# A change to a kernel

A Trainium2 kernel in raw Bass. Each change is traced through the code before it is run; then its result is given, and at the end why.

## The inputs

The reference program's inputs, by name, type and shape:

~~~text
x: float32 [64, 64, 256]
cond_1024: float32 [64, 256]
L0_cond_weight: float32 [512, 512]
L0_cond_bias: float32 [512]
L1_cond_gate_w: float32 [768, 4]
L1_cond_gate_b: float32 [4]
L1_cond_time_w: float32 [256, 8]
L1_cond_time_b: float32 [8]
L1_cond_ew1: float32 [4, 256, 1024]
L1_cond_eb1: float32 [4, 1024]
L1_cond_ew2: float32 [4, 1024, 256]
L1_cond_eb2: float32 [4, 256]
L1_cond_sw1: float32 [256, 1024]
L1_cond_sb1: float32 [1024]
L1_cond_sw2: float32 [1024, 256]
L1_cond_sb2: float32 [256]
~~~

## The kernel

This version passes the check below. Parts that the changes do not touch are left out, as marked.

~~~python
from contextlib import ExitStack
import concourse.bass as bass
from concourse import mybir
F32 = mybir.dt.float32
F32R = mybir.dt.float32r
BF16 = mybir.dt.bfloat16
I32 = mybir.dt.int32
ALU = mybir.AluOpType
ACT = mybir.ActivationFunctionType
AX_X = mybir.AxisListType.X
P = 128
B = 64
T = 64
D = 256
K = D // P
E = 4
HID = 1024
NCH = HID // P
GT = 8
NG = T // GT
NS = NG + 1
QT = 4
SLOTS = 8
WIDE = 12
LAST = 10
HEAD = T // 3
PROP = T - 2 * HEAD
EARLY = [0, 5, 10]
# ... lines 29 to 35 stand in the diff
WCOLS = K * HID
RING = 3
ORDER = [E, 0, 3, 1, 2]
RUNS = [(0, 1, T, T), (0, 2, 2 * HEAD, PROP), (HEAD, 1, T, T - HEAD), (0, 1, T, T)]
TOKS = [n * length for _, n, _, length in RUNS]
# ... lines 41 to 58 stand in the diff
C_FIRST = [2, 3, 0, 1]
FIRST_PIECES = [0, 2, 4, 1, 3, 5, 6, 7]
PIECE_AT = {3: [0], 4: [1], 5: [2, 3], 6: [4], 7: [5], GT: [6], GT + 1: [7]}
PUT_OFF = [[], [], [], [0, 1], [2, 3], [4, 5], [6, 7], [8, 9], [10, 11], [12, 13], [14, 15], [16, 17],
           [18, 20], [19, 21], [22], [23]]
# ... lines 64 to 78 stand in the diff
S_B1, S_B2, S_GW, S_TW, S_GB, S_TB, S_B0 = 0, 40, 50, 74, 90, 94, 102
S_END = 106
def cond_resid_kernel(nc, x, w0, w_exp, small, consts, out):
    ctx = ExitStack()
    with ctx:
        def sb(name, shape, dt=F32):
            return ctx.enter_context(nc.sbuf_tensor(name, shape, dt))
# ... lines 86 to 90 left out
        x_hl = sb("x_hl", [P, 2, K, T, B], F32R)
        w_buf = [sb(f"w_buf{i}", [P, 2, 2 * WCOLS], F32R) for i in range(2)]
        shared_buf = sb("shared_buf", [P, 4096], F32R)
        xg = shared_buf[:].rearrange("p (i s k n) -> p i s k n", i=2, s=2, k=K)
# ... lines 95 to 99 left out
        pick = y_all[0:B, 0:NSLOT]
# ... lines 101 to 111 left out
        h_r = sb("h_r", [P, K, B])
        h_b = sb("h_b", [P, 3, K, B], BF16)
        seg = sb("seg", [P, 3, K, B])
        con = sb("con", [P, C_END])
        turn = sb("turn", [P, 2])
        gs = sb("gs", [P, 96])
        w_col, w_bias = gs[:, 0:LAST], gs[:, LAST:2 * LAST]
# ... lines 119 to 130 stand in the diff
        yp = [zy[:, 4 + k] for k in range(K)]
        gp, lists = zy[:, 0], zy[:, 1]
        y_rest = zy[:, 0]
        y_last = [zy[:, 2 + k] for k in range(K)]
        mod_f = gs[0:B, 0:8]
        logit = gs[0:B, 8:12]
        nmax = gs[0:B, 12:13]
        ex = gs[0:B, 13:17]
        esum = gs[0:B, 17:18]
        score = gs[0:B, 18:22]
        rank4 = gs[0:B, 22:38].rearrange("p (e j) -> p e j", j=E)
        tie4 = gs[0:B, 65:81].rearrange("p (e j) -> p e j", j=E)
        rank = gs[0:B, 38:42]
# ... lines 144 to 151 stand in the diff
        gslot2 = gs[0:B, 91:92]
        cut3 = gs[0:B, 92:92 + len(CUT_AT)]
        cmp_w = slot_w[0:B, :]
# ... lines 155 to 163 left out
        piece_hi, piece_done = sem("piece_hi"), sem("piece_done")
# ... lines 165 to 169 left out
        l1_done, l2_done, part_done, y_read = sem("l1_done"), sem("l2_done"), sem("part_done"), sem("y_read")
# ... lines 171 to 173 left out
        sel_done, pos_mm, starts_done, pick_done, list_mm, batches_done = (
            sem(n) for n in ("sel_done", "pos_mm", "starts_done", "pick_done", "list_mm", "batches_done"))
        pick_w_done, weight_mm = sem("pick_w_done"), sem("weight_mm")
        dve_math = sem("dve_math")
# ... lines 178 to 180 left out
        NP = 2 * WCOLS // PIECE
        def w_of(i):
            return w_buf[i % 2]
        def kept(part, j, n):
            return w_of(E + 1)[:, part, j * KEEP:j * KEEP + n]
        def chunk_of(j, n, keep):
            if keep:
                return kept(0, j, n), kept(1, j, n)
            return g_hi[:, j % 2, 0:n], g_lo[:, j % 2, 0:n]
        def raw_of(j, n, keep):
# ... lines 191 to 199 stand in the diff
            if isinstance(q, int) and q in (0, NS - 1):
                return slice(0, QT) if q == 0 else slice(T - QT, T)
            return bass.ds(q * GT - QT, GT)
# ... lines 203 to 213 left out
        def tokens_of(t, e, b):
            first, n, step, length = RUNS[e]
            v = t[..., first:first + n * length, bass.ds(b, 1)]
            if len(v.shape) == 5:
                v = v.rearrange("p s k (i t) b -> p (s k) i (t b)", i=n)
            else:
                v = v.rearrange("p k (i t) b -> p k i (t b)", i=n)
            return bass.AP(v.tensor, v.offset, [list(v.ap[0]), list(v.ap[1]), [step * B, n], [B, length]])
        def half_of(t, par, b):
            v = t[..., bass.ds(par * PROP_AT, PROP), bass.ds(b, 1)]
            if len(v.shape) == 5:
# ... lines 225 to 231 stand in the diff
            return bass.AP(v.tensor, v.offset, [list(v.ap[0]), list(v.ap[1]), [TOKS[MASKED_EXPERT], WIDE]])
        block = ctx.enter_context(nc.Block())
        @block.sync
        def _(sp):
# ... lines 236 to 239 left out
            for n in range(len(ORDER) * NP):
                if n == RING:
# ... lines 242 to 245 left out
                    sp.dma_start(con[:], consts).then_inc(s_con, 16)
                if n >= RING:
                    sp.wait_ge(piece_done, n - RING + 1)
                sp.dma_start(stage[:, n % RING], w_exp[ORDER[n // NP], :, piece_at(n)]).then_inc(piece_in[n % RING], 16)
# ... lines 250 to 256 left out
        def _(pool):
            def x_low(s):
                pool.tensor_tensor(x_hl[:, 1, :, bass.ds(s, 1), :], acc[:, :, bass.ds(s, 1), :],
                                   x_hl[:, 0, :, bass.ds(s, 1), :].bitcast(F32), ALU.subtract).then_inc(xs_done, 1)
            def split_x(s, own):
                pool.tensor_copy(x_hl[:, 0, :, bass.ds(s, 1), :], acc[:, :, bass.ds(s, 1), :]).then_inc(xs_hi, 1)
                pool.wait_ge(xs_hi, own)
                x_low(s)
            def add_h(s, i, late=False):
# ... lines 266 to 272 left out
                pool.tensor_tensor(lo, a, hi.bitcast(F32), ALU.subtract).then_inc(x1_done, 1)
# ... lines 274 to 325 left out
            for c in range(T - QT, NS * NCH):
# ... lines 327 to 331 left out
                if c >= T - QT + 2:
                    pool.wait_ge(l2_done, c - 1)
                pool.wait_ge(ghi_done, c + 1)
# ... lines 335 to 341 stand in the diff
                pool.wait_ge(gather_done, r + 1)
                pool.tensor_tensor(turn[:, 1:2], turn[:, 0:1], turn[:, 0:1], ALU.mult)
                for s in range(PER[q]):
                    dst = xg[:, bass.ds(r % 2, 1), :, :, slot_cols(q, s)]
                    if q == SPLIT and s == WIDE - 1:
                        last = pool.tensor_copy(dst.rearrange("p i s k n -> p (i s k) n"),
                                                half_of(x_hl, (r - sv[q]) % 2, bs[s]))
                    else:
# ... lines 350 to 358 stand in the diff
                            gather(r, q)
                    else:
# ... lines 361 to 368 left out
        def _(act):
            def seed(buf, done):
                act.activation(zy[:, 2 * buf:2 * buf + 2].rearrange("p a (m n) -> p (a m) n", m=K),
                               bias_z.unsqueeze(2).to_broadcast([P, 2 * K, QT * B]), ACT.Copy).then_inc(done, 1)
            def seed_next(a):
                act.activation(zb[:, 0, a, :, 2:QT].rearrange("p m t b -> p m (t b)"),
                               bias_z[:, a * K:(a + 1) * K].unsqueeze(2).to_broadcast([P, K, (QT - 2) * B]), ACT.Copy).then_inc(seeded_next, 1)
            def seed_half(buf, a, done):
                act.activation(zy[:, 2 * buf + a].rearrange("p (m n) -> p m n", m=K),
                               bias_z[:, a * K:(a + 1) * K].unsqueeze(2).to_broadcast([P, K, QT * B]), ACT.Copy).then_inc(done, 1)
# ... lines 379 to 387 left out
            def gelu_chunk(g, j, e, n, very_first=False, keep=False):
                c = g * NCH + j
                act.wait_ge(l1_done, c + 1)
                if not very_first:
                    act.wait_ge(glo_done, c - 3 if keep and j >= 2 else c - 1)
                act.activation(raw_of(j, n, keep), hp[j % 2][:, 0:n], ACT.Gelu_apprx_tanh,
                               bias=par[:, S_B1 + e * NCH + j:S_B1 + e * NCH + j + 1]).then_inc(gelu_done, 1)
                act.wait_ge(gelu_done, c + 1)
                if keep:
                    act.wait_ge(l2_done, c - NCH + 1)
                elif not very_first:
                    act.wait_ge(l2_done, c - 1)
                act.activation(chunk_of(j, n, keep)[0], raw_of(j, n, keep), ACT.Copy).then_inc(ghi_done, 1)
            def x_high(t):
                act.activation(x_hl[:, 0, :, t, :], acc[:, :, t, :], ACT.Copy).then_inc(xa_hi, 1)
            def piece_high(n):
                act.wait_ge(piece_in[n % RING], 16 * (n // RING + 1))
                act.activation(w_of(n // NP)[:, 0, piece_at(n)], stage[:, n % RING], ACT.Copy).then_inc(piece_hi, 1)
# ... lines 406 to 423 left out
            for i in range(GT):
# ... lines 425 to 430 left out
                if i == 1:
                    act.wait_ge(s_x4, 16)
                    act.activation(x_hl[:, 0, :, QT:GT], acc[:, :, QT:GT], ACT.Copy).then_inc(x4_hi, 1)
# ... lines 434 to 440 left out
                if i:
                    act.wait_ge(x1_sum, i)
                    act.activation(x_hl[:, 0, :, i - 1, :], acc[:, :, i - 1, :], ACT.Copy).then_inc(x1a_hi, 1)
# ... lines 444 to 462 left out
            with act.Fori(3, NG) as g:
                for i in range(GT):
                    q, j = chunk_at(g, i)
                    tanh(g * GT + i, i, i // QT)
                    gelu_chunk(q, j, E, width(q))
            for c in range(T - QT, NS * NCH):
                if c == T - QT + 1:
# ... lines 470 to 481 stand in the diff
                        with act.Else():
                            for j in range(NCH):
                                gelu_chunk(r + NS, j, e, n)
# ... lines 485 to 507 stand in the diff
        def _(dve):
            count = [0]
            def link(ins):
                count[0] += 1
                ins.then_inc(dve_math, 1)
                dve.wait_ge(dve_math, count[0])
            def split_lo(g, j, n, keep=False):
# ... lines 515 to 517 left out
                dve.tensor_tensor(lo, raw_of(j, n, keep), hi.bitcast(F32), ALU.subtract).then_inc(glo_done, 1)
            def piece_low(n):
                w = w_of(n // NP)
                dve.wait_ge(piece_hi, n + 1)
                dve.tensor_tensor(w[:, 1, piece_at(n)], stage[:, n % RING], w[:, 0, piece_at(n)].bitcast(F32),
                                  ALU.subtract).then_inc(piece_done, 1)
            def split_state(s, h):
                dve.wait_ge(h1_done, s + 2)
                dve.wait_ge(h_done, s + 2)
                dve.tensor_tensor(h_b[:, 1], h, h_b[:, 0], ALU.subtract).then_inc(h2_done, 1)
                dve.tensor_tensor(h_r[:], h, h_b[:, 0], ALU.subtract).then_inc(hr_done, 1)
                dve.wait_ge(hr_done, s + 2)
                dve.wait_ge(h2_done, s + 2)
                dve.tensor_tensor(h_b[:, 2], h_r[:], h_b[:, 1], ALU.subtract).then_inc(h3_done, 1)
            def cell(s, i, first=False):
                dve.wait_ge(tanh_c, s + 1)
                dve.wait_ge(h_done, s + 1)
                dve.tensor_tensor(d_t[:], h_f[:, i % 2], uc[:, 1], ALU.subtract).then_inc(d_done, 1)
                dve.wait_ge(d_done, s + 1)
                dve.wait_ge(tanh_done, s + 1)
                dve.scalar_tensor_tensor(out=d_t[:], in0=uc[:, 0], scalar=1.0, in1=d_t[:],
                                         op0=ALU.add, op1=ALU.mult).then_inc(q_done, 1)
                dve.wait_ge(q_done, s + 1)
                dve.scalar_tensor_tensor(out=h_b[:, 0], in0=d_t[:], scalar=0.5, in1=uc[:, 1],
                                         op0=ALU.mult, op1=ALU.add).then_inc(h1_done, 1)
                if not first:
                    dve.wait_ge(x1_sum, s - 1)
                dve.scalar_tensor_tensor(out=h_f[:, 1 - i % 2], in0=d_t[:], scalar=0.5, in1=uc[:, 1],
                                         op0=ALU.mult, op1=ALU.add).then_inc(h_done, 1)
                split_state(s, h_f[:, 1 - i % 2])
            def shared_out(g, y):
                dve.wait_ge(l2_done, (g + 1) * NCH)
                dve.wait_ge(x1_done, T if isinstance(g, int) and g == NS - 1 else g * GT + QT)
                for k in range(K):
                    a = acc[:, k, steps_of(g), :].rearrange("p t b -> p (t b)")
                    last = dve.scalar_tensor_tensor(out=a, in0=y[k][:, 0:width(g)], scalar=par[:, S_B2 + E * K + k:S_B2 + E * K + k + 1],
# ... lines 554 to 618 left out
            def gate_means():
# ... lines 620 to 625 left out
                dve.tensor_scalar(agg[:, 1:3], agg[:, 1:3], 1.0 / (HEAD + PROP), None, ALU.mult).then_inc(agg_done, 1)
            def gate_logits():
# ... lines 628 to 632 left out
                dve.tensor_scalar(nmax, nmax, -1.0, None, ALU.mult).then_inc(nmax_done, 1)
            def gate_choice():
# ... lines 635 to 648 left out
                link(dve.tensor_tensor(wsel, sel, score, ALU.mult))
                link(dve.tensor_reduce(den, wsel, AX_X, ALU.add))
                link(dve.tensor_scalar(den, den, 1e-8, None, ALU.add))
                link(dve.reciprocal(den, den))
# ... lines 653 to 682 stand in the diff
                                                  op0=ALU.is_equal, op1=ALU.add))
                dve.scalar_tensor_tensor(out=pick, in0=iota, scalar=gslot2, in1=pick,
                                         op0=ALU.is_equal, op1=ALU.add).then_inc(pick_done, 1)
            def gate_weights():
                link(dve.tensor_scalar(pick_w, iota, gslot[:, 0:1], wsel[:, 0:1], ALU.is_equal, ALU.mult))
# ... lines 688 to 704 stand in the diff
                    dve.wait_ge(glo_done, c)
                    split_lo(c // NCH, c % NCH, width(c // NCH))
            dve.wait_ge(s_con, 16)
            iota = con[0:B, C_IOTA:C_IOTA + NSLOT]
# ... lines 709 to 712 left out
            dve.wait_ge(list_mm, 1)
            parity = con[0:1, C_IOTA:C_IOTA + 2].unsqueeze(1).to_broadcast([1, NSLOT // 2, 2])
            dve.tensor_tensor(slot_b[0:1, WIDE:WIDE + NSLOT].rearrange("p (a n) -> p a n", n=2),
                              lists[0:1, 0:NSLOT].rearrange("p (a n) -> p a n", n=2), parity, ALU.max).then_inc(batches_done, 1)
            dve.wait_ge(batches_done, 1)
# ... lines 718 to 726 stand in the diff
                    out=y_w[:, k, a * n:b * n].rearrange("p (s n) -> p s n", n=n),
                    in0=bank[:, a * n:b * n].rearrange("p (s n) -> p s n", n=n),
                    scalar=par[:, S_B2 + e * K + k:S_B2 + e * K + k + 1],
# ... lines 730 to 739 stand in the diff
                    ws = slot_w[:, bass.ds(r * WIDE, per)].unsqueeze(2).to_broadcast([P, per, n])
                    for k in range(K):
                        b2 = par[:, S_B2 + e * K + k:S_B2 + e * K + k + 1]
                        last = dve.scalar_tensor_tensor(
                            out=y_w[:, k, 0:per * n].rearrange("p (s n) -> p s n", n=n),
                            in0=y_bank(r)[k][:, 0:per * n].rearrange("p (s n) -> p s n", n=n),
                            scalar=b2, in1=ws, op0=ALU.add, op1=ALU.mult)
                        if q == SPLIT:
                            last = dve.scalar_tensor_tensor(
# ... lines 749 to 751 left out
                        last.then_inc(yw_done, k + 1)
                dve.wait_ge(yw_done, (r + 1) * len(PHASES))
                if q == SPLIT:
                    keep = con[:, C_MASK:C_END][:, bass.ds((r - sv[q]) % 2, WIDE)]
                    dve.tensor_tensor(masked_steps(y_w), masked_steps(y_w), keep.unsqueeze(1).to_broadcast([P, K, WIDE]),
                                      ALU.mult).then_inc(y_read, 1)
# ... lines 758 to 761 left out
            def batches(at, n):
                return nc.values_load_multi_w_load_instructions(slot_b[0:1, bass.ds(at, n)], engines=(mybir.EngineType.DVE,), min_val=0, max_val=B - 1,
# ... lines 764 to 770 stand in the diff
                        dve.wait_ge(y_read, r + NS)
                    order_add(r * WIDE + 1, s)
                    src = y_w[:, :, slot_cols(q, s)]
                    if q == SPLIT and s == WIDE - 1:
                        dst = half_of(acc, (group - sv[q]) % 2, b)
                    else:
                        dst = tokens_of(acc, e, b)
# ... lines 778 to 787 stand in the diff
                dve.tensor_scalar(w_bias, w_col, par[:, S_B2 + e * K + 1:S_B2 + e * K + 2], None, ALU.mult).then_inc(w_ready, 1)
                for i, (k, a, b) in enumerate(PHASES):
                    if i == 0:
                        dve.wait_ge(part_done, (r + NS) * 2 + 1)
                        weigh_phase(r, q, i)
                        dve.wait_ge(yw_done, r * len(PHASES) + 1)
                    for s in range(a, b):
# ... lines 795 to 798 left out
                        dst = tokens_of(acc[:, k:k + 1], e, bs[s])
                        src = y_w[:, k:k + 1, s * n:(s + 1) * n].rearrange("p k (a n) -> p k a n", a=RUNS[e][1])
                        dve.tensor_tensor(dst, dst, src, ALU.add).then_inc(add_done, 1 if s < LAST - 1 else WIDE - s)
                    if b == LAST:
                        dve.wait_ge(add_done, (r + 2 + k) * WIDE + 1)
# ... lines 804 to 809 left out
            dve.sem_inc(add_done, WIDE + 1)
            split_lo(NS, 1, n0)
# ... lines 812 to 821 stand in the diff
                            split_lo(r + NS, j, n, keep)
                            if slots_at(q, PER[q], j - 2):
                                add_slots(r, q, slots_at(q, PER[q], j - 2))
# ... lines 825 to 853 stand in the diff
                return pe.matmul(out_, lhsT=lhsT, rhs=rhs, start=start, stop=stop, skip_group_check=True)
            def x_part(s, buf, m):
# ... lines 856 to 868 left out
            def x_direct(s, m):
                z = first_z(m // 2) if s == 0 else zb[:, 0, m // 2, :, s:s + 2]
                for k in range(K):
                    last = mm(z[:, m % 2].rearrange("p t b -> p (t b)"), raw_w0[:, k, m * P:(m + 1) * P],
                              acc[:, k, s:s + 2].rearrange("p t b -> p (t b)"), False, k == K - 1)
                return last
            def first_step():
# ... lines 876 to 883 left out
                for m in C_FIRST:
                    last = x_direct(0, m)
                    if m == 2 * K - 1:
                        last.then_inc(c_done, 1)
                last.then_inc(z_done, 1)
            def h_part(s, i, buf):
                for a, ready in enumerate((h1_done, h2_done, h3_done)):
                    pe.wait_ge(ready, s + 1)
                    for m in C_FIRST:
                        o = z_of(s, i, buf, m // 2)[:, m % 2]
                        for k in range(K):
                            for b in range(3 - a):
                                last = mm(o, wh[:, b, k, m * P:(m + 1) * P], h_b[:, a, k], False, a == 2)
# ... lines 897 to 899 left out
            def layer1(g, j, w, src, n, very_first=False):
# ... lines 901 to 903 left out
                for k in range(K):
# ... lines 905 to 908 left out
                    last = mm(hp[j % 2][:, 0:n], w[:, 0, o:o + P], lo, False, k == K - 1)
                last.then_inc(l1_done, 1)
            def layer2(g, j, w, y, n):
# ... lines 912 to 918 left out
                for m in range(K):
                    o = WCOLS + j * D + m * P
                    last = mm(y[m][:, 0:n], w[:, 0, o:o + P], g_lo[:, j % 2, 0:n], False, j == NCH - 1)
# ... lines 922 to 940 left out
            for i, bank in enumerate([hp[0], hp[1], zy[:, 4], zy[:, 5], zy[:, 0], zy[:, 1]] + [zy[:, 2], zy[:, 3]] * 5):
                last = mm(bank[:, 0:512], none[:, 0:P], none[:, 0:512], True, True)
                if i in (1, 5, 15):
                    last.then_inc(opened, 1)
            def steps(g, last_group=False):
                head = g if isinstance(g, int) and g < 2 else None
                for i in range(GT):
# ... lines 948 to 950 left out
                    else:
# ... lines 952 to 954 left out
                        if head == 0 and i == 1:
                            pe.wait_ge(silu_done, 1)
                            for k in range(K):
                                last = mm(yp[0][0:B, 0:2 * E], silu[:, k * B:(k + 1) * B], par[:, S_TW + 2 * E * k:S_TW + 2 * E * (k + 1)],
# ... lines 959 to 969 left out
                    elif head == 0 and i == 1:
                        pe.wait_ge(seeded_next, 2)
                        for m in range(K):
                            last = x_direct(2, m)
                        last.then_inc(raw_read, 1)
# ... lines 975 to 993 left out
                    if head == 0:
                        if i == QT + 1:
                            pe.wait_ge(x1_done, QT)
                            pe.wait_ge(piece_done, 2)
# ... lines 998 to 1004 left out
                    if head == 0 and i == QT + 2:
                        pe.wait_ge(piece_done, 3)
                    if head == 1 and i in (2, 4):
                        pe.wait_ge(piece_done, 7 if i == 2 else NP)
                    if i < QT + 2:
                        layer2(g - 1, i + 2, w_of(0), y0, width(g - 1))
                    else:
                        if i == QT + 2 and head != 0:
                            pe.wait_ge(y_read, g)
                        layer2(g, i - QT - 2, w_of(0), y0, width(g))
            steps(0)
            steps(1)
# ... lines 1017 to 1023 stand in the diff
                    pe.wait_ge(x1_done, T)
                layer1(q, c % NCH, w_of(0), group_src(q), width(q))
                if j in BOUNDS_AT:
                    sv += group_bounds(pe, BOUNDS_AT[j])
                if j == POS_AT:
                    pe.wait_ge(sel_done, 1)
                    mm(gp[:, 2 * E:3 * E], ones_f[0:B], sel, True, True)
                    mm(gp[0:B, E:2 * E], con[0:B, C_TRI:C_TRI + B], sel, False, True).then_inc(pos_mm, 1)
                q = (c - 2) // NCH
                layer2(q, (c - 2) % NCH, w_of(0), y_last if q == NS - 1 else y0, width(q))
                if j == 0:
                    pe.wait_ge(agg_done, 1)
                    for i in range(3):
                        for k in range(K):
                            a = i * K + k
                            last = mm(gp[0:B, 0:E], agg[:, i, k], par[:, S_GW + E * a:S_GW + E * (a + 1)],
                                      a == 0, a == 3 * K - 1)
# ... lines 1041 to 1047 stand in the diff
                if n2:
                    pe.wait_ge(piece_done, i * NP + NP // 2)
                    pe.wait_ge(gather_done, r2 + 2)
                for j in range(2):
                    if n2:
                        layer1(r2 + NS, j, w2, src_of(r2, n2), n2)
                    layer2(r + NS, NCH - 2 + j, w, y, n)
            def turnover_halves(r, i, n, w, y, more):
                if more:
                    pe.wait_ge(piece_done, i * NP + NP // 2)
                    pe.wait_ge(gather_done, r + 3)
                for j in range(2):
                    if more:
                        layer1(r + 1 + NS, j, w, src_of(r + 1, n), n)
                    if j == 1:
                        phase_hi(1, 0, w, y, n)
                        phase_hi(1, 1, w, y, n)
                    pe.wait_ge(ghi_done, (r + NS) * NCH + NCH - 1 + j)
                    phase_hi(0, NCH - 2 + j, w, y, n)
                for j in range(NCH - LOW_LAG, NCH):
                    pe.wait_ge(glo_done, (r + NS) * NCH + j + 1)
                    last = phase_lo(0, j, w, y, n)
                last.then_inc(part_done, 1)
                for j in range(NCH):
                    if j >= 2:
                        phase_hi(1, j, w, y, n)
                    last = phase_lo(1, j, w, y, n)
                last.then_inc(part_done, 1)
                pe.wait_ge(y_read, r + NS)
                for j in range(NCH):
                    phase_hi(2, j, w, y, n)
                    phase_lo(2, j, w, y, n).then_inc(l2_done, 1)
            n0 = COLS[0]
# ... lines 1081 to 1097 stand in the diff
                            phase_hi(0, j - 2, w, y, n)
                            if j >= LOW_LAG:
# ... lines 1100 to 1114 stand in the diff
    from concourse.bass_utils import run_bass_kernel_spmd
    def rows(a, n):
        a = np.asarray(a)
        return np.ascontiguousarray(a.reshape(n, P, -1).transpose(1, 0, 2).reshape(P, -1))
    g = {k: np.asarray(v) for k, v in inputs.items()}
# ... lines 1120 to 1129 left out
    both = np.concatenate([routed, E + routed])
    small = np.concatenate([
        b1, b2, rows(g[pre + "gate_w"][:, routed], 3 * K), rows(g[pre + "time_w"][:, both], K),
        np.broadcast_to(g[pre + "gate_b"][routed], (P, E)), np.broadcast_to(g[pre + "time_b"][both], (P, 2 * E)),
        rows(g["L0_cond_bias"], 2 * K), cond.reshape(P, K * B)], axis=1)
# ... lines 1135 to 1148 stand in the diff
        a = np.ascontiguousarray(a)
        arrays[f"in_{name}"] = a
# ... lines 1151 to 1156 left out
~~~

## The check

Each version is built for the chip and then run in the instruction-level simulator with its race detector on. The run must end, and the outputs must be finite and agree with the reference within bounds. A version can fail by a data race, a semaphore race, a deadlock, NaN or inf, wrong values, a read of memory that it has not written, or a refusal by the build. The simulator fills memory that was never written with NaN and refuses most reads of bytes that still belong to an earlier tile.

## Change 1, to the kernel above

~~~diff
--- before.py
+++ after.py
@@ -29,7 +29,7 @@
 IN_RANGE = "a slot holds the number of the one batch that took it, or 0 or 1"
 PHASES = [(0, 0, LAST), (1, 0, 6), (1, 6, LAST)]
 LOW_LAG = 3
-MAXG = (2 * B + (SLOTS - 1) * E) // SLOTS
+MAXG = (2 * B + (SLOTS - 1) * E + 3) // SLOTS
 NSLOT = MAXG * WIDE
 PIECE = 512
 KEEP = 448
@@ -41,18 +41,35 @@
 MASKED_EXPERT, MASKED_STEP = 1, HEAD
 PROP_AT = 2 * HEAD
 assert PROP == HEAD + 1
-SPLIT = 2
-assert ORDER[SPLIT + 1] == MASKED_EXPERT
-PER = [SLOTS, SLOTS, WIDE, LAST]
+RUN_OF = [0, 0, 3, 1, 2]
+WEIGHTS_OF = [1, 1, 2, 3, 4]
+LOADS = [2, None, 3, 4, None]
+NQ = len(RUN_OF)
+END = NQ - 1
+SHORT = 5
+SPLIT, SPLIT_E = 3, 2
+assert RUN_OF[SPLIT] == ORDER[SPLIT_E + 1] == MASKED_EXPERT
+PER = [SLOTS, SHORT, SLOTS, WIDE, LAST]
 PAIR = 2 * WIDE - 1
-COLS = [TOKS[e] * p - (PROP if q == SPLIT else 0) for q, (e, p) in enumerate(zip(ORDER[1:], PER))]
+COLS = [TOKS[e] * p - (PROP if q == SPLIT else 0) for q, (e, p) in enumerate(zip(RUN_OF, PER))]
 MANY = 4096
-GROUP_AT = [[j * p for j in range(SLOTS)] for p in PER]
-GROUP_AT[SPLIT] = [j // 2 * PAIR + j % 2 * (WIDE - 1) for j in range(SLOTS)]
-JUMP_AT = [[j * p for j in range(1, SLOTS)] for p in PER]
-JUMP_AT[SPLIT] = [j * PAIR for j in range(1, SLOTS)]
-JUMP = [WIDE - p for p in PER]
-JUMP[SPLIT] = 1
+LESS = SLOTS - SHORT
+FEWEST = 3
+NC, NJ = 7, 8
+def over(values, n):
+    return [v for v in values if v < B] + [MANY] * (n - sum(v < B for v in values))
+GROUP_AT = [over([SLOTS * j - LESS * a for j in range(FEWEST + a // 3, B)], NC) for a in (1, 2, 3)]
+GROUP_AT += [over([SLOTS * j for j in range(1, B)], NC),
+             over([(j // 2 * PAIR + j % 2 * (WIDE - 1)) for j in range(1, B)], NC),
+             over([LAST * j for j in range(1, B)], NC)]
+NCNT = len(GROUP_AT)
+FIRST_RUN = [[-1, 1, 1, 0, 0, 0, FEWEST + 1 - LESS], [1, 0, 0, 0, 0, 0, FEWEST], [1, 0, 0, 1, 0, 0, FEWEST + 1],
+             [1, 0, 0, 1, 1, 0, FEWEST + 2], [1, 0, 0, 1, 1, 1, FEWEST + 3]]
+START_OF = [[0] * (NCNT + 1), *FIRST_RUN[1:4], FIRST_RUN[0], FIRST_RUN[4]]
+COL_OF = [0, 4, 1, 2, 3, 5]
+JUMP_AT = [[SLOTS * j for j in range(1, NJ + 1)], over([SLOTS * j for j in range(1, B)], NJ),
+           over([PAIR * j for j in range(1, B)], NJ), over([LAST * j for j in range(1, B)], NJ)]
+JUMP = [WIDE - SLOTS, WIDE - SLOTS, 1, WIDE - LAST]
 CUT_AT = [j * PAIR + WIDE - 1 for j in range(3)]
 assert CUT_AT[-1] + PAIR >= B and COLS[SPLIT] <= 512
 POS_AT, LIST_AT = 2, 5
@@ -64,15 +81,15 @@
 X_PARTS = [[0, 1], [2], [3], []]
 X_HIGH_AT = {1: [GT, GT + 1], 2: [GT + 2, GT + 3]}
 DVE_LOW = {6: 2, 7: 5, 8: SLOTS}
-BOUNDS_AT = {9: (0, 1), 10: (2, 3), 11: (4,)}
+BOUNDS_AT = {9: (1, 2), 10: (3, 4), 11: (5,)}
 C_TRI = 0
 C_IOTA = C_TRI + B
 C_BIDX = C_IOTA + NSLOT
-C_EIGHTS = C_BIDX + 32
-C_TIE = C_EIGHTS + E * SLOTS
+C_EIGHTS = C_BIDX + 1
+C_TIE = C_EIGHTS + NCNT * NC
 C_CUM = C_TIE + E * E
-C_JUMP = C_CUM + (E + 1) * E
-C_BY = C_JUMP + E * (SLOTS - 1)
+C_JUMP = C_CUM + (NQ + 1) * (NCNT + 1)
+C_BY = C_JUMP + E * NJ
 C_CUT = C_BY + E
 C_MASK = C_CUT + len(CUT_AT)
 C_END = C_MASK + WIDE + 1
@@ -119,12 +136,13 @@
         bias_z = gs[:, 82:82 + 2 * K]
         silu = con[:, 0:K * B]
         rest = g_f
-        cmp8 = h_r[:, 0, 0:E * SLOTS].rearrange("p (e s) -> p e s", e=E)
+        cmp_c = h_r[:, 0, 0:NCNT * NC].rearrange("p (e s) -> p e s", s=NC)
+        cmp_j = h_r[0:B, 0, 0:E * NJ].rearrange("p (e s) -> p e s", s=NJ)
         ones_f = d_t[:].rearrange("p k b -> p (k b)")
-        cum = h_r[:, 1, 0:(E + 1) * E].rearrange("p (q e) -> p q e", e=E)
+        cum = h_r[:, 1, 0:(NQ + 1) * (NCNT + 1)].rearrange("p (q e) -> p q e", q=NQ + 1)
         slot_w = uc[:].rearrange("p i k b -> p (i k b)")[:, 0:NSLOT]
         slot_b = h_f[0:1].rearrange("p i k b -> p (i k b)")[:, 0:WIDE + NSLOT].bitcast(I32)
-        starts = sb("starts", [P, E + 1], I32)
+        starts = gs[:, 30:30 + NQ + 1].bitcast(I32)
         zy = psum("zy", [P, 3 * K, 512])
         zb = zy[:, 0:4].rearrange("p (i a) (m t b) -> p i a m t b", i=2, m=2, t=QT)
         hp = [psum(f"hp{i}", [P, 512]) for i in range(2)]
@@ -144,8 +162,12 @@
         sel = gs[0:B, 42:46]
         wsel = gs[0:B, 46:50]
         den = gs[0:B, 50:51]
-        ngr = gs[:, 51:55]
-        start_f = gs[:, 55:60]
+        cnt = gs[:, 65:65 + NCNT]
+        ngr = gs[:, 72:72 + NCNT + 1]
+        start_f = gs[:, 51:51 + NQ + 1]
+        full = start_f[:, COL_OF[1]:COL_OF[1] + 1]
+        more = gs[0:B, 22:22 + NJ]
+        past = gs[0:B, 57:58]
         gslot = gs[0:B, 60:64]
         before = gs[0:B, 86:86 + E]
         cut = gs[0:B, 90:91]
@@ -191,9 +213,9 @@
             if keep and j % 4 >= 2:
                 return stage[:, j % 2, 0:n]
             return g_f[:, j % 2, 0:n]
-        def group_bounds(eng, which=range(E + 1)):
+        def group_bounds(eng, which=range(1, NQ + 1)):
             eng.wait_ge(starts_done, 1)
-            return [eng.value_load(starts[0:1, e:e + 1], min_val=0, max_val=MAXG) for e in which]
+            return [eng.value_load(starts[0:1, COL_OF[q]:COL_OF[q] + 1], min_val=0, max_val=MAXG) for q in which]
         def y_bank(r):
             return [zy[:, bass.ds(((r + 1) % 2) * K + 2 + k, 1), :].rearrange("p i n -> p (i n)") for k in range(K)]
         def steps_of(q):
@@ -225,7 +247,7 @@
                 return v.rearrange("p s k t b -> p (s k) (t b)")
             return v.rearrange("p k t b -> p k (t b)")
         def slot_cols(q, s):
-            n = TOKS[ORDER[q + 1]]
+            n = TOKS[RUN_OF[q]]
             return slice(s * n, COLS[q] if s == PER[q] - 1 else (s + 1) * n)
         def masked_steps(t):
             v = t[:, :, MASKED_STEP:MASKED_STEP + 1]
@@ -335,7 +357,7 @@
                 pool.tensor_tensor(g_lo[:, c % 2, 0:n], g_f[:, c % 2, 0:n], g_hi[:, c % 2, 0:n].bitcast(F32),
                                    ALU.subtract).then_inc(glo_done, 1)
             def gather(r, q):
-                e = ORDER[q + 1]
+                e = RUN_OF[q]
                 bs = nc.values_load_multi_w_load_instructions(slot_b[0:1, bass.ds(r * WIDE + WIDE, PER[q])], engines=(mybir.EngineType.Pool,), min_val=0, max_val=B - 1,
                                                                   skip_runtime_bounds_check_because=IN_RANGE)[1]
                 pool.wait_ge(l1_done, (r + NS - 1) * NCH)
@@ -350,9 +372,9 @@
                         last = pool.tensor_copy(dst.rearrange("p i s k (a n) -> p (i s k) a n", a=RUNS[e][1]),
                                                 tokens_of(x_hl, e, bs[s]))
                 last.then_inc(gather_done, 1)
-            sv = group_bounds(pool)
+            sv = [0] + group_bounds(pool)
             pool.wait_ge(batches_done, 1)
-            for q in range(E):
+            for q in range(NQ):
                 with pool.Fori(sv[q], sv[q + 1]) as r:
                     if q == 0:
                         with pool.If(0 < r):
@@ -470,12 +492,15 @@
                     act.wait_ge(nmax_done, 1)
                     act.activation(ex, logit, ACT.Exp, bias=nmax).then_inc(exp_done, 1)
                 gelu_chunk(c // NCH, c % NCH, E, width(c // NCH))
-            sv = group_bounds(act)
-            for q in range(E):
-                e = ORDER[q + 1]
+            sv = [0] + group_bounds(act)
+            for q in range(NQ):
+                e = RUN_OF[q]
                 n = COLS[q]
                 with act.Fori(sv[q], sv[q + 1]) as r:
-                    if q < E - 1:
+                    if q < END and LOADS[q] is None:
+                        for j in range(NCH):
+                            gelu_chunk(r + NS, j, e, n)
+                    elif q < END:
                         with act.If(sv[q] < r):
                             for j in range(NCH):
                                 gelu_chunk(r + NS, j, e, n)
@@ -485,23 +510,23 @@
                                 if pieces_at(j) == [0]:
                                     act.wait_ge(l2_done, (r + NS) * NCH)
                                 for m in pieces_at(j):
-                                    piece_high((q + 2) * NP + m)
+                                    piece_high(LOADS[q] * NP + m)
                     else:
                         for j in range(NCH):
                             if j == 2:
-                                act.wait_ge(piece_done, (q + 2) * NP)
+                                act.wait_ge(piece_done, len(ORDER) * NP)
                             gelu_chunk(r + NS, j, e, n, keep=True)
-            n = TOKS[ORDER[E]]
+            n = TOKS[RUN_OF[END]]
             act.wait_ge(w_ready, 1)
             for i in range(1, len(PHASES)):
                 k, a, b = PHASES[i]
                 if i < len(PHASES) - 1:
-                    act.wait_ge(part_done, (sv[E] + NS) * 2)
+                    act.wait_ge(part_done, (sv[NQ] + NS) * 2)
                 else:
-                    act.wait_ge(l2_done, (sv[E] + NS) * NCH)
+                    act.wait_ge(l2_done, (sv[NQ] + NS) * NCH)
                 for s in range(a, b):
                     c = slice(s * n, (s + 1) * n)
-                    bank = y_rest if i == 2 else zy[:, bass.ds((sv[E] % 2) * K + 2 + k, 1), :].rearrange("p i n -> p (i n)")
+                    bank = y_rest if i == 2 else zy[:, bass.ds((sv[NQ] % 2) * K + 2 + k, 1), :].rearrange("p i n -> p (i n)")
                     act.activation(y_w[:, k, c], bank[:, c], ACT.Identity, bias=w_bias[:, s:s + 1],
                                    scale=w_col[:, s:s + 1]).then_inc(yw_last, 1)
         @block.vector
@@ -653,30 +678,36 @@
                 link(dve.tensor_scalar(wsel, wsel, den, None, ALU.mult))
             def gate_slots():
                 dve.wait_ge(pos_mm, 1)
-                link(dve.tensor_copy(ngr, gp[:, 2 * E:3 * E]))
-                link(dve.tensor_tensor(cmp8[:], ngr.unsqueeze(2).to_broadcast([P, E, SLOTS]),
-                                       con[:, C_EIGHTS:C_EIGHTS + E * SLOTS].rearrange("p (e s) -> p e s", e=E), ALU.is_gt))
-                link(dve.tensor_reduce(ngr, cmp8[:], AX_X, ALU.add))
-                link(dve.tensor_scalar(ngr, ngr, 1.0, None, ALU.max))
-                link(dve.tensor_tensor(cum[:], ngr.unsqueeze(1).to_broadcast([P, E + 1, E]),
-                                       con[:, C_CUM:C_CUM + (E + 1) * E].rearrange("p (q j) -> p q j", j=E), ALU.mult))
-                link(dve.tensor_reduce(start_f, cum[:], AX_X, ALU.add))
-                dve.tensor_copy(starts[:], start_f).then_inc(starts_done, 1)
+                dve.tensor_copy(cnt[:, 0:3], gp[:, 2 * E:2 * E + 1].to_broadcast([P, 3]))
+                link(dve.tensor_copy(cnt[:, 3:NCNT], gp[:, 2 * E + 1:3 * E]))
+                link(dve.tensor_tensor(cmp_c, cnt.unsqueeze(2).to_broadcast([P, NCNT, NC]),
+                                       con[:, C_EIGHTS:C_EIGHTS + NCNT * NC].rearrange("p (e s) -> p e s", s=NC), ALU.is_gt))
+                dve.memset(ngr[:, NCNT:NCNT + 1], 1.0)
+                link(dve.tensor_reduce(ngr[:, 0:NCNT], cmp_c, AX_X, ALU.add))
+                link(dve.tensor_tensor(cum, ngr.unsqueeze(1).to_broadcast([P, NQ + 1, NCNT + 1]),
+                                       con[:, C_CUM:C_CUM + (NQ + 1) * (NCNT + 1)].rearrange("p (q j) -> p q j", q=NQ + 1), ALU.mult))
+                link(dve.tensor_reduce(start_f, cum, AX_X, ALU.add))
+                dve.tensor_copy(starts, start_f).then_inc(starts_done, 1)
                 pos = gp[0:B, E:2 * E]
-                jump = con[0:B, C_JUMP:C_JUMP + E * (SLOTS - 1)].rearrange("p (e s) -> p e s", e=E)
-                dve.tensor_tensor(cut3, pos[:, SPLIT:SPLIT + 1].to_broadcast([B, len(CUT_AT)]),
-                                  con[0:B, C_CUT:C_CUT + len(CUT_AT)], ALU.is_equal)
-                link(dve.tensor_tensor(cmp8[0:B, :, 0:SLOTS - 1], pos.unsqueeze(2).to_broadcast([B, E, SLOTS - 1]),
-                                       jump, ALU.is_ge))
+                jump = con[0:B, C_JUMP:C_JUMP + E * NJ].rearrange("p (e s) -> p e s", s=NJ)
+                dve.tensor_scalar(more, iota[:, 1:1 + NJ], full[0:B], 0.0, ALU.subtract, ALU.max)
+                link(dve.tensor_tensor(cut3, pos[:, SPLIT_E:SPLIT_E + 1].to_broadcast([B, len(CUT_AT)]),
+                                       con[0:B, C_CUT:C_CUT + len(CUT_AT)], ALU.is_equal))
+                link(dve.scalar_tensor_tensor(out=jump[:, 0], in0=more, scalar=-float(LESS), in1=jump[:, 0],
+                                              op0=ALU.mult, op1=ALU.add))
+                link(dve.tensor_tensor(cmp_j, pos.unsqueeze(2).to_broadcast([B, E, NJ]), jump, ALU.is_ge))
                 dve.tensor_reduce(cut, cut3, AX_X, ALU.add)
-                link(dve.tensor_reduce(before, cmp8[0:B, :, 0:SLOTS - 1], AX_X, ALU.add))
+                link(dve.tensor_reduce(before, cmp_j, AX_X, ALU.add))
+                dve.tensor_scalar(past, before[:, 0:1], full[0:B], 0.0, ALU.subtract, ALU.max)
                 dve.tensor_scalar(cut, cut, 2.0 * MANY, WIDE - 2.0 * MANY, ALU.mult, ALU.add)
                 link(dve.tensor_tensor(before, before, con[0:B, C_BY:C_BY + E], ALU.mult))
+                dve.scalar_tensor_tensor(out=before[:, 0:1], in0=past, scalar=float(LESS), in1=before[:, 0:1],
+                                         op0=ALU.mult, op1=ALU.add)
                 link(dve.tensor_scalar(gslot, start_f[0:B, 0:E], float(WIDE), float(MANY), ALU.mult, ALU.add))
                 link(dve.scalar_tensor_tensor(out=gslot, in0=sel, scalar=-float(MANY), in1=gslot, op0=ALU.mult, op1=ALU.add))
                 link(dve.tensor_tensor(gslot, gslot, gp[0:B, E:2 * E], ALU.add))
                 link(dve.tensor_tensor(gslot, gslot, before, ALU.add))
-                dve.tensor_tensor(gslot2, gslot[:, SPLIT:SPLIT + 1], cut, ALU.add)
+                dve.tensor_tensor(gslot2, gslot[:, SPLIT_E:SPLIT_E + 1], cut, ALU.add)
                 link(dve.tensor_scalar(pick, iota, gslot[:, 0:1], None, ALU.is_equal))
                 for q in range(1, E):
                     link(dve.scalar_tensor_tensor(out=pick, in0=iota, scalar=gslot[:, q:q + 1], in1=pick,
@@ -688,17 +719,17 @@
                 for q in range(1, E):
                     link(dve.tensor_scalar(cmp_w, iota, gslot[:, q:q + 1], wsel[:, q:q + 1], ALU.is_equal, ALU.mult))
                     link(dve.tensor_tensor(pick_w, pick_w, cmp_w, ALU.add))
-                link(dve.tensor_scalar(cmp_w, iota, gslot2, wsel[:, SPLIT:SPLIT + 1], ALU.is_equal, ALU.mult))
+                link(dve.tensor_scalar(cmp_w, iota, gslot2, wsel[:, SPLIT_E:SPLIT_E + 1], ALU.is_equal, ALU.mult))
                 dve.tensor_tensor(pick_w, pick_w, cmp_w, ALU.add).then_inc(pick_w_done, 1)
             def gather_first():
-                n = TOKS[ORDER[1]]
+                n = TOKS[RUN_OF[0]]
                 bs = nc.values_load_multi_w_load_instructions(slot_b[0:1, WIDE:WIDE + SLOTS], engines=(mybir.EngineType.DVE,), min_val=0, max_val=B - 1,
                                                                   skip_runtime_bounds_check_because=IN_RANGE)[1]
                 at = 0
                 for j, upto in DVE_LOW.items():
                     for s in range(at, upto):
-                        dst = xg[:, 0, :, :, s * n:(s + 1) * n].rearrange("p s k (a n) -> p (s k) a n", a=RUNS[ORDER[1]][1])
-                        last = dve.tensor_copy(dst, tokens_of(x_hl, ORDER[1], bs[s]))
+                        dst = xg[:, 0, :, :, s * n:(s + 1) * n].rearrange("p s k (a n) -> p (s k) a n", a=RUNS[RUN_OF[0]][1])
+                        last = dve.tensor_copy(dst, tokens_of(x_hl, RUN_OF[0], bs[s]))
                     if upto == SLOTS:
                         last.then_inc(gather_done, 1)
                     at, c = upto, T - QT + j
@@ -718,9 +749,9 @@
             gather_first()
             shared_out(NS - 2, yp)
             gate_weights()
-            sv = group_bounds(dve)
+            sv = [0] + group_bounds(dve)
             def weigh_phase(r, q, i):
-                e, n = ORDER[q + 1], TOKS[ORDER[q + 1]]
+                e, n = RUN_OF[q], TOKS[RUN_OF[q]]
                 k, a, b = PHASES[i]
                 bank = y_rest if i == 2 else y_bank(r)[k]
                 dve.scalar_tensor_tensor(
@@ -730,10 +761,10 @@
                     in1=slot_w[:, bass.ds(r * WIDE + a, b - a)].unsqueeze(2).to_broadcast([P, b - a, n]),
                     op0=ALU.add, op1=ALU.mult).then_inc(yw_done, 1)
             def weigh(r, q):
-                e, n, per = ORDER[q + 1], TOKS[ORDER[q + 1]], PER[q] - (q == SPLIT)
+                e, n, per = RUN_OF[q], TOKS[RUN_OF[q]], PER[q] - (q == SPLIT)
                 dve.wait_ge(l2_done, (r + NS + 1) * NCH)
                 dve.wait_ge(add_done, (r + 1) * WIDE + 1)
-                if q == E - 1:
+                if q == END:
                     for i in range(len(PHASES)):
                         weigh_phase(r, q, i)
                 else:
@@ -764,7 +795,7 @@
                                                                   skip_runtime_bounds_check_because=IN_RANGE)[1]
             def add_slots(r, q, slots):
                 group = r - 1
-                e = ORDER[q + 1]
+                e = RUN_OF[q]
                 bs = batches(r * WIDE + slots[0], len(slots))
                 for s, b in zip(slots, bs):
                     if s == 0:
@@ -778,10 +809,10 @@
                         src = src.rearrange("p k (a n) -> p k a n", a=RUNS[e][1])
                     dve.tensor_tensor(dst, dst, src, ALU.add).then_inc(add_done, 1 if s < PER[q] - 1 else WIDE - s)
             def slots_at(q, per, i):
-                cuts = [min((3 if q == E - 1 else 2) * c, per) for c in range(NCH)]
+                cuts = [min((3 if q == END else 2) * c, per) for c in range(NCH)]
                 return list(range(cuts[i], cuts[i + 1])) if i + 1 < len(cuts) else []
             def finish_last(r, q, bs):
-                e, n = ORDER[q + 1], TOKS[ORDER[q + 1]]
+                e, n = RUN_OF[q], TOKS[RUN_OF[q]]
                 dve.wait_ge(add_done, (r + 1) * WIDE + 1)
                 dve.tensor_copy(w_col, slot_w[:, bass.ds(r * WIDE, LAST)]).then_inc(col_done, 1)
                 dve.wait_ge(col_done, 1)
@@ -812,10 +843,9 @@
             dve.wait_ge(weight_mm, 1)
             dve.tensor_copy(slot_w[:], lists[:, NSLOT:2 * NSLOT])
             last_bs = []
-            for q in range(E):
-                e = ORDER[q + 1]
+            for q in range(NQ):
                 n = COLS[q]
-                keep = q == E - 1
+                keep = q == END
                 with dve.Fori(sv[q], sv[q + 1]) as r:
                     with dve.If(sv[q] < r):
                         for j in range(2, NCH):
@@ -825,29 +855,29 @@
                     with dve.Else():
                         for j in range(2, NCH):
                             split_lo(r + NS, j, n, keep)
-                            i = j - 2 if q == E - 1 else j - 3
+                            i = j - 2 if q == END else j - 3
                             if q and i >= 0 and slots_at(q, PER[q - 1], i):
                                 add_slots(r, q - 1, slots_at(q, PER[q - 1], i))
-                            if q == E - 1 and j == NCH - 2:
+                            if q == END and j == NCH - 2:
                                 dve.wait_ge(add_done, (r + 1) * WIDE + 1)
                                 dve.sem_inc(head_ready, 1)
-                            if q < E - 1:
+                            if LOADS[q] is not None:
                                 for m in (pieces_at(1) if j == 2 else []) + pieces_at(j):
-                                    piece_low((q + 2) * NP + m)
+                                    piece_low(LOADS[q] * NP + m)
                     with dve.If(r + 1 < sv[q + 1]):
                         split_lo(r + NS + 1, 0, n, keep)
                         weigh(r, q)
                         split_lo(r + NS + 1, 1, n, keep)
                     with dve.Else():
-                        if q < E - 1:
-                            nn, keep_next = COLS[q + 1], q + 1 == E - 1
+                        if q < END:
+                            nn, keep_next = COLS[q + 1], q + 1 == END
                             split_lo(r + NS + 1, 0, nn, keep_next)
                             weigh(r, q)
                             split_lo(r + NS + 1, 1, nn, keep_next)
                         else:
                             finish_last(r, q, last_bs)
                 if q + 1 < len(EARLY):
-                    last_bs += batches(sv[E] * WIDE + EARLY[q], EARLY[q + 1] - EARLY[q])
+                    last_bs += batches(sv[NQ] * WIDE + EARLY[q], EARLY[q + 1] - EARLY[q])
         @block.tensor
         def _(pe):
             def mm(out_, lhsT, rhs, start, stop=False):
@@ -1017,7 +1047,7 @@
             with pe.Fori(2, NG - 1) as g:
                 steps(g)
             steps(NG - 1, True)
-            sv = []
+            sv = [0]
             for c in range(T - QT, NS * NCH):
                 q, j = c // NCH, c - T + QT
                 if q == NS - 1:
@@ -1041,7 +1071,7 @@
                     last.then_inc(gate_mm, 1)
                 if j == LIST_AT:
                     pe.wait_ge(pick_done, 1)
-                    mm(lists[0:32, 0:NSLOT], con[0:B, C_BIDX:C_BIDX + 32], pick, True, True).then_inc(list_mm, 1)
+                    mm(lists[0:1, 0:NSLOT], con[0:B, C_BIDX:C_BIDX + 1], pick, True, True).then_inc(list_mm, 1)
             def src_of(r, n):
                 return lambda part, k: xg[:, bass.ds(r % 2, 1), part, k, 0:n].rearrange("p i n -> p (i n)")
             def turnover(r, i, n, w, y, r2, n2, w2):
@@ -1081,17 +1111,18 @@
             turnover(-1, 1, width(NS - 1), w_of(0), y_last, 0, n0, w_of(1))
             pe.wait_ge(pick_w_done, 1)
             mm(lists[:, NSLOT:2 * NSLOT], ones_f[0:B], pick_w, True, True).then_inc(weight_mm, 1)
-            for q in range(E):
+            for q in range(NQ):
                 n = COLS[q]
-                w = w_of(q + 1)
+                i = WEIGHTS_OF[q]
+                w = w_of(i)
                 with pe.Fori(sv[q], sv[q + 1]) as r:
                     y = y_bank(r) + [y_rest]
                     for j in range(2, NCH):
                         layer1(r + NS, j, w, src_of(r, n), n)
                         if j == 2:
                             pe.wait_ge(y_read, r + NS - 1)
-                            pe.wait_ge(piece_done, (q + 2) * NP)
-                        if q < E - 1:
+                            pe.wait_ge(piece_done, (i + 1) * NP)
+                        if q < END:
                             layer2(r + NS, j - 2, w, y, n)
                         else:
                             pe.wait_ge(ghi_done, (r + NS) * NCH + j - 1)
@@ -1100,15 +1131,15 @@
                                 pe.wait_ge(glo_done, (r + NS) * NCH + j - LOW_LAG + 1)
                                 phase_lo(0, j - LOW_LAG, w, y, n)
                     with pe.If(r + 1 < sv[q + 1]):
-                        if q < E - 1:
-                            turnover(r, q + 1, n, w, y, r + 1, n, w)
+                        if q < END:
+                            turnover(r, i, n, w, y, r + 1, n, w)
                         else:
-                            turnover_halves(r, q + 1, n, w, y, True)
+                            turnover_halves(r, i, n, w, y, True)
                     with pe.Else():
-                        if q < E - 1:
-                            turnover(r, q + 2, n, w, y, r + 1, COLS[q + 1], w_of(q + 2))
+                        if q < END:
+                            turnover(r, WEIGHTS_OF[q + 1], n, w, y, r + 1, COLS[q + 1], w_of(WEIGHTS_OF[q + 1]))
                         else:
-                            turnover_halves(r, q + 1, n, w, y, False)
+                            turnover_halves(r, i, n, w, y, False)
 def kernel(**inputs):
     import numpy as np
     import concourse.bacc as bacc
@@ -1135,14 +1166,14 @@
     consts = np.zeros((P, C_END), np.float32)
     consts[0:B, C_TRI:C_TRI + B] = np.triu(np.ones((B, B)), 1)
     consts[:, C_IOTA:C_IOTA + NSLOT] = np.arange(NSLOT)
-    consts[:, C_BIDX:C_BIDX + 32] = np.arange(P)[:, None]
-    consts[:, C_EIGHTS:C_EIGHTS + E * SLOTS] = np.array(GROUP_AT).ravel()
-    consts[:, C_JUMP:C_JUMP + E * (SLOTS - 1)] = np.array(JUMP_AT).ravel()
+    consts[:, C_BIDX] = np.arange(P)
+    consts[:, C_EIGHTS:C_EIGHTS + NCNT * NC] = np.array(GROUP_AT).ravel()
+    consts[:, C_JUMP:C_JUMP + E * NJ] = np.array(JUMP_AT).ravel()
     consts[:, C_BY:C_BY + E] = JUMP
     consts[:, C_CUT:C_CUT + len(CUT_AT)] = CUT_AT
     consts[:, C_MASK + WIDE] = 1.0
     consts[:, C_TIE:C_TIE + E * E] = (routed[None, :] < routed[:, None]).ravel()
-    consts[:, C_CUM:C_CUM + (E + 1) * E] = np.tril(np.ones((E + 1, E)), -1).ravel()
+    consts[:, C_CUM:C_CUM + (NQ + 1) * (NCNT + 1)] = np.array(START_OF).ravel()
     nc = bacc.Bacc("TRN2", target_bir_lowering=False, num_devices=1)
     arrays, args = {}, []
     for name, a in (("x", x), ("w0", w0), ("w_exp", w_exp), ("small", small), ("consts", consts)):
~~~

### Trace

1. The diff in order.
 - Constants: MAXG, queue tables of five queues (`RUN_OF`, `WEIGHTS_OF`, `LOADS`), `SHORT = 5`, `PER`, `COLS`, thresholds, `START_OF`, `COL_OF`, `JUMP_AT`, `BOUNDS_AT`, `C_*` offsets.
 - Buffers: `cmp_c`, `cmp_j`, `cum` in `h_r`; `starts` moves into `gs[:, 30:36]`; `cnt`, `ngr`, `start_f`, `more`, `past` in `gs`.
 - `group_bounds` reads `COL_OF` columns; `sv = [0] + ...` on every engine.
 - Pool, ACT, DVE, PE loops run over NQ; ACT and DVE load pieces by `LOADS`; PE takes weights by `WEIGHTS_OF`.
 - `gate_slots` is rewritten and writes into `con`.
 - The list matmul shrinks to one output row; the host constants follow.

2. Group counts of the first expert. `GROUP_AT` rows: a=1 gives 21,29,...,61; a=2 gives 18,...,58; a=3 gives 23,...,63. Each has 6 values and one MANY, so 7 = NC. The others hold 7, 5 and 6 values padded to 7, so the array is 6x7. With g1, g2, g3 the numbers of thresholds exceeded, the total is 3+g1 and `full` is 1+g2+g3-g1.
 - Count 0: total 3, full 1, short 2, room 18.
 - 19: full 2, short 1, room 21.
 - 22: total 4, full 1, short 3, room 23.
 - 24: full 2, short 2, room 26.
 - 61: total 8, full 7, room 61.
 - 62: total 9, full 6, short 3, room 63.
 - 64: full 7, short 2, room 66.
 Room always suffices, and queues 0 and 1 both have at least one trip. The other queues have at least one by the +1 terms of `START_OF`.

3. Can the total exceed MAXG = 159//8 = 19, which `value_load` and NSLOT = 228 rely on? Counts sum to 128, each at most 64. Counts (0,64,0,64) give 3+8+1+7 = 19; (0,41,24,63) gives 3+6+3+7 = 19; (62,41,12,13) gives 9+6+2+2 = 19; (62,33,12,21) gives 9+5+2+3 = 19. Reaching 20 from (0,49,..) needs 61+24 in the last two, but 79 remain; the other corners tried fall short likewise. The deepest list read ends at 19*12 + 10 = 238, within WIDE+NSLOT = 240.

4. Start columns. `COL_OF = [0,4,1,2,3,5]`: queue 1 reads column 4, which is `FIRST_RUN[0]`, the full count; queue 2 reads column 1, 3+g1. `start_f[0:B, 0:E]` stays columns 0..3, the starts of the four experts in `sel` order. PE collects (1,2), (3,4), (5,) after `[0]`, six entries in order.

5. Slot numbers. `more` is max(j-full, 0) for j=1..8, and the changed `jump[:, 0]` is 8j-3*more. For full=1: 8, 13, 18. `before` is then group g, and slot = pos + 4g + 3*past. Position 13 gives g=2, past=1: 13+8+3 = 24 = 2*12. Nine groups need 8 thresholds, and NJ = 8. `past` is taken from `before` before the multiply by C_BY, as it must be.

6. Are DVE hazards closed? The Trainium skill, VectorE page, warns that a following read can be stale without a semaphore or an intervening operation.
 - `cnt[:, 0:3]` has no link, but the linked copy of `cnt[:, 3:NCNT]` follows.
 - `memset` of `ngr[:, 6:7]` is followed by the linked reduce, before `cum` reads it.
 - `more` is followed by the linked `cut3`, then read.
 - `past` is followed by `cut` and the linked multiply, then read.
 - the update of `before[:, 0:1]` has two linked operations on `gslot` before its read.
 Each consumer has both an intervening operation and a completed wait on a later one.

7. Aliases in `gs`. `more` is 22:30 and `starts` 30:36, over `rank4` 22:38, whose use belongs to the earlier `gate_choice`. `cnt` 65:71 and `ngr` 72:79 lie over `tie4` 65:81, equally dead. `start_f` 51:57, `past` 57 and `gslot` 60:64 are disjoint; `bias_z` starts at 82. Does anything overwrite `starts` while other engines load it? `w_col` and `w_bias` reach only column 19, and `more` stops at 29. The loads wait on `starts_done`.

8. `h_r` aliases: 42 columns for `cmp_c`, 32 for `cmp_j`, 42 for `cum`, all within 64. `cmp_j` replaces `cmp_c` after the linked reduce. The DVE write to `con` touches only the first jump row, after `wait_ge(s_con, 16)`; PE reads C_TRI and C_BIDX in other columns. `con` grows by 10+22+4-31 = 5 columns, a trivial amount.

9. Operands. `full[0:B]` is a [64,1] pointer scalar starting at partition 0, as are the tensors. No instruction takes two PSUM tensors. The list matmul has one stationary column and writes `lists[0:1]`; the reader takes `lists[0:1, 0:NSLOT]` only. Is a one-column output acceptable? The PSUM page of the Trainium skill rounds only status bits up to a quadrant; no reader touches rows 1..31 of that result.

10. Weights. Queue 0: weights 1 in buffer 1, loading 2 into buffer 0. Queue 1: weights 1, no load. Queue 2: weights 2, loading 3 into buffer 1. Could that overwrite weights 1 under queue 1's last group? ACT waits `l2_done, (r + NS) * NCH` at piece 0, with r the first trip of queue 2, so every earlier layer2 is complete. Queue 3 loads 4 into buffer 0 by the same wait. The END queue keeps chunks in `w_of(E + 1)`, buffer 1, while its weights sit in buffer 0.

11. Waits on `piece_done`. PE waits (i+1)*NP: 2NP, 2NP, 3NP, 4NP, 5NP. Sources: ACT and DVE produce pieces 2NP.. during queue 0's first trip, 3NP.. in queue 2's, 4NP.. in queue 3's. The turnover out of queue 0 waits for 1.5 NP, already met; out of queue 1 it waits for 2.5 NP, from queue 0. ACT and DVE agree: queue 1 has no pieces on either side (`LOADS[1]` is None). No cycle follows.

12. Adds. Queue 1 has 5 slots; the last add increments by WIDE-4 = 8, so a group still adds 12. Queue 2's first trip adds them with i=0..2 (cuts 0,2,4,5). SPLIT's 12 are finished in END by cuts of 3, i=0..3. An odd slot count makes slot 4 and the next slot 0 both able to hold batch 0: is that a read-after-write race on `acc`? `weigh` first waits `add_done, (r + 1) * WIDE + 1`, so group r-1's adds are complete before any of group r's. Within a group the parity still alternates; `order_add`'s body is not shown, but its base and s are unaltered.

13. `[0]` as a Python bound: `Fori(0, sv[1])` and `sv[0] < r`. Pool already had `pool.If(0 < r)`, and loops with integer bounds exist; a mixed pair is not printed elsewhere, and whether the builder takes it cannot be settled here. `last_bs` reads after queues 0 and 1 use `sv[NQ]`, giving all 10 slots. The `gather` of queue 1 writes 5*64 = 320 columns, and layer1 reads n=320.

14. Weighing. No step found a fault. The riskiest new access is the reload of buffer 1 after two queues share weights 1, closed by `act.wait_ge(l2_done, (r + NS) * NCH)`. What stays open is the mixed loop bound and the one-row matmul. The forecast is a pass.

Verdict before the run: it passes the check (chance of passing: 84 in 100).

### Result

The version failed with a data race.

~~~text
RaceCondition: Single-core race (core 0)
WRITE(gs) without proper synchronization with prior op READ(gs) which is DVE instruction #592, but this WRITE is only synchronized with DVE instructions through #591.
Prior Instruction I-3793 : DVE TensorScalarPtr wait:S[dve_math]>=30 out=[dt.float32@gs_set+57:[[96, 64], [1, 1]]] in=[dt.float32@gs_set+86:[[96, 64], [1, 1]], dt.float32@gs_set+55:[[96, 64], [1, 1]], 0] op0=AluOpType.subtract reverse0=False op1=AluOpType.max reverse1=False apply_transpose=False is_tensor_scalar_addr=False is_scalar_tensor_tensor=False is_tensor_tensor_scan=False negate_second_output=False 
Current Instruction I-3795 : DVE TensorTensor out=[dt.float32@gs_set+86:[[96, 64], [1, 4]]] in=[dt.float32@gs_set+86:[[96, 64], [1, 4]], dt.float32@con_set+425:[[445, 64], [1, 4]]] op=AluOpType.mult  update:S[dve_math]++1
~~~

## Trying a fix

The prior instruction, I-3793, is the new `past` operation: it writes `gs` column 57 and reads column 86, which is `before[:, 0:1]`, and column 55, which is `full`. The current one, I-3795, is the multiply by `C_BY`; it writes columns 86 to 89. It is ordered only through DVE #591, because `past` is #592, has no link, and only the unlinked `cut` update stands between them. For the checker, the multiply can therefore overwrite `before` while `past` still reads it. Step 6 checked reads of `past`, not this write after its read. A repair can wait for `past` before the multiply. Linking `past` itself names the exact reader. Of the other new unlinked operations printed, none has an input that is overwritten before a completed link.

~~~diff
--- before.py
+++ after.py
@@ -699,5 +699,5 @@
                 dve.tensor_reduce(cut, cut3, AX_X, ALU.add)
                 link(dve.tensor_reduce(before, cmp_j, AX_X, ALU.add))
-                dve.tensor_scalar(past, before[:, 0:1], full[0:B], 0.0, ALU.subtract, ALU.max)
+                link(dve.tensor_scalar(past, before[:, 0:1], full[0:B], 0.0, ALU.subtract, ALU.max))
                 dve.tensor_scalar(cut, cut, 2.0 * MANY, WIDE - 2.0 * MANY, ALU.mult, ALU.add)
                 link(dve.tensor_tensor(before, before, con[0:B, C_BY:C_BY + E], ALU.mult))
~~~

The link makes DVE wait for `past` before the `cut` update and the multiply, so the write of `before` follows the completed read. `count` is advanced inside `link`, so later `dve_math` thresholds move together, and no other printed code waits on that semaphore. No storage or order changes. What remains is a fault that the early stop hid, in the one-row list matmul, the queue of five slots or the shared weights; the recounted waits and slot numbers favour a pass. Chance of passing: 86 in 100.

The patched version passed the check.

The run confirms that linking `past` removes the reported race and that nothing else in the check fails; the patched version was not run on a chip. The patch cures the fault in the order that the checker requires. It gives up the freedom to start the `cut` update and the multiply before `past` completes. Linking the `cut` update instead would also put a wait after `past`; no run tested that. The printed lines show no second place to mend.

## Why change 1 failed

For this checker, as its message shows, program order on the Vector engine does not order an overwrite such as this one, through a wider view than the one read, after the earlier read: an explicit drain or a completed wait that covers the reader, for instance one on the reader or on a later Vector instruction, must come first. Before the change, the only printed reader of `before` between the linked reduce and the multiply was the multiply itself, so the pair was in order.

The Trainium skill's VectorE page measures stale reads after writes, which one intervening operation removed. Here the order is a write after a read, `cut` intervenes and the queue is strict FIFO, so harm on a chip is unproven.

The trace in hindsight. Step 6 went wrong. It asked only whether a later read sees an earlier write, and of `past` it said "`past` is followed by `cut` and the linked multiply, then read." That protects the bytes of `past`. It does not protect `before[:, 0:1]`, which the same instruction reads.

For the later read of `past` the linked multiply is a sound safeguard, because its wait completes before that read. It cannot guard its own overwrite, because `link` prints `ins.then_inc(dve_math, 1)` first and `dve.wait_ge(dve_math, count[0])` after it. Step 5 quoted the order of the `past` line and the multiply, but treated it as a matter of value only.

Listing each added instruction's inputs against the next writer would have shown the pair. The thresholds of step 2 and the slot numbers of step 5 hold when recounted. Step 6 also counts two linked operations on `gslot` before the read of `before[:, 0:1]`, where the failing version has three; that slip is harmless.

To carry over. When an unlinked Vector instruction is inserted before another that overwrites one of its inputs, through another view (the in-place multiply here writes four columns where `past` reads one) or without reading it, check its inputs as well as its output: an explicit drain or a completed wait that covers the reader, for instance one on the reader or on a later Vector instruction, must stand between that read and the overwrite, and a link on the overwriting instruction itself comes too late for this checker.
